# A change to a kernel

A Trainium2 kernel in raw Bass. Each change is traced through the code before it is run; then its result is given, and at the end why.

## The inputs

From the reference program:

~~~python
kernel_name = 'mk_gnn_preln_d1_gnn_r8_fca230'
_drawn_inputs = setup_inputs
def setup_inputs(seed: int=0):
    np.random.seed(seed)
    _w = jnp.asarray
    def _rec_inputs():
        import jax
        import jax.numpy as jnp
        _gk = jax.random.key(seed)
        x = -0.000202 + 1 * jax.random.normal(jax.random.fold_in(_gk, 1), (6250, 64), jnp.float32)
        _s = jax.random.randint(jax.random.fold_in(_gk, 2), (100000,), 0, 6250, jnp.int32)
        _d = jax.random.randint(jax.random.fold_in(_gk, 3), (100000,), 0, 6250, jnp.int32)
        _loop = jnp.arange(6250, dtype=jnp.int32)
        src = jnp.concatenate([_s, _d, _loop])
        dst = jnp.concatenate([_d, _s, _loop])
        _o = jnp.argsort(dst, stable=True)
        src = src[_o]
        dst = dst[_o]
        edge_attr_64 = -5.16925e-05 + 1.00005 * jax.random.normal(jax.random.fold_in(_gk, 11), (206250, 64), jnp.float32)
        return (x, src, dst, edge_attr_64)
    x, src, dst, edge_attr_64 = _rec_inputs()
    def _L0_gnn_setup():
        import jax, jax.numpy as jnp
        import numpy as np
        N_NODES = 12500
        N_EDGES = 200000
        D = 64
        key = jax.random.key(seed)
        ks = jax.random.split(key, 7)
        x = jax.random.normal(ks[0], (N_NODES, D), dtype=jnp.float32)
        edge_index = jax.random.randint(ks[1], (2, N_EDGES), 0, N_NODES, dtype=jnp.int64)
        edge_attr = jax.random.normal(ks[2], (N_EDGES, D), dtype=jnp.float32)
        s = 1.0 / np.sqrt(D)
        W1 = jax.random.normal(ks[3], (D, D), dtype=jnp.float32) * s
        b1 = jnp.zeros((D,), dtype=jnp.float32)
        W2 = jax.random.normal(ks[4], (D, D), dtype=jnp.float32) * s
        b2 = jnp.zeros((D,), dtype=jnp.float32)
        return {'x': x, 'edge_index': edge_index, 'edge_attr': edge_attr, 'W1': W1, 'b1': b1, 'W2': W2, 'b2': b2}
    _L0_gnn_all = _L0_gnn_setup()
    _L0_gnn_in = {k: v for k, v in _L0_gnn_all.items() if k in ('W1', 'b1', 'W2', 'b2')}
    del _L0_gnn_all
    return {'x': x, 'src': src, 'dst': dst, 'edge_attr_64': edge_attr_64, 'L0_gnn_W1': _L0_gnn_in['W1'], 'L0_gnn_b1': _L0_gnn_in['b1'], 'L0_gnn_W2': _L0_gnn_in['W2'], 'L0_gnn_b2': _L0_gnn_in['b2']}
def setup_inputs(seed=0):
    import zlib
    import numpy as np
    out = dict(_drawn_inputs(seed))
    spreads = {'L0_gnn_b1': (0.0, 0.8), 'L0_gnn_b2': (0.0, 0.8)}
    factors = {}
    for name, (base, spread) in spreads.items():
        noise = np.random.default_rng([zlib.crc32(name.encode()), seed]).standard_normal(out[name].shape)
        drawn = base * np.exp(spread * noise) if base else spread * noise
        out[name] = jnp.asarray(drawn.astype(out[name].dtype))
    for name, factor in factors.items():
        out[name] = (out[name] * factor).astype(out[name].dtype)
    return out
~~~

## The kernel

This version passes the check below. Parts that the changes do not touch are left out, as marked.

~~~python
from contextlib import ExitStack
import numpy as np
import concourse.bass as bass
from concourse import mybir
from concourse.alu_op_type import AluOpType as ALU
ACT = mybir.ActivationFunctionType
F32 = mybir.dt.float32
I32 = mybir.dt.int32
AX_X = mybir.AxisListType.X
P = 128
D = 64
EPS = 1e-5
N_NODES = 6250
N_EDGES = 206250
NODES_PER_PART = -(-N_NODES // P)
NODES_PAD = NODES_PER_PART * P
GROUP = 7
N_GROUPS = NODES_PER_PART // GROUP
assert N_GROUPS * GROUP == NODES_PER_PART
TILES_PER_CHUNK = 13
CHUNK = TILES_PER_CHUNK * P
N_CHUNKS = -(-N_EDGES // CHUNK)
EDGES_PAD = N_CHUNKS * CHUNK
SLOTS = 4
PAIR = 2
PAIRS = SLOTS // PAIR
TURNS = N_CHUNKS // SLOTS
assert TURNS * SLOTS == N_CHUNKS
MARGIN = 8
WIN = 64
AGG_COLS = MARGIN + NODES_PAD + WIN
BLOCK = 64
ENDS = 2
SEGMENT_STEPS = 3
N_BLOCKS = NODES_PAD // BLOCK
BANK = 512
TURN_ROWS = (4, GROUP - 4)
TURNS_BESIDE = ((0, 1, 2, 3), (4, 5), (6,), ())
FIRST_HALF = 4
NEAR_CHUNKS, FAR_CHUNKS = slice(0, 3 * SLOTS), slice(3 * SLOTS, N_CHUNKS)
PART = 192
FIRST_PART_TURN = 2
LOOP_PARTS = TURNS - FIRST_PART_TURN
LOOP_NODES = LOOP_PARTS * PART
LAST_NODES = 6048
END_PARTS = ((LOOP_NODES, LAST_NODES), (LAST_NODES, NODES_PAD))
END_COLS = NODES_PAD - LOOP_NODES
PENULT, LAST = LOOP_PARTS, LOOP_PARTS + 1
N_PARTS = LOOP_PARTS + len(END_PARTS)
LAST_CHUNK = -(-LAST_NODES * N_EDGES // (N_NODES * CHUNK)) + 1
assert LOOP_NODES < LAST_NODES and N_CHUNKS - SLOTS < LAST_CHUNK < N_CHUNKS
WEIGHT_LOADS = 6
PE_TILES = (4, 4, 4, 4)
PE_FIRST = (4, 4, 4, 4)
PE_MAX = max(PE_TILES)
PE_TURN = sum(PE_TILES)
CHUNKS_FREE = 2
CANDS_FREE = CHUNKS_FREE * PE_TILES[0]
assert PE_FIRST[-1] == PE_TILES[-1] and PE_MAX >= max(PE_FIRST)
CAND = GROUP
KEY_BLOCKS = N_GROUPS
DVE_BLOCKS = 2
KEYS_BEHIND = 1
POOL_LOW = 3
FIRST_NEAR = 1
NEAR_GROUPS = sum(len(g) for g in TURNS_BESIDE[:FIRST_NEAR + 1])
CAND_BANKS = 4
F16 = mybir.dt.float16
BF16 = mybir.dt.bfloat16
SCALE = 2048.0
assert D ** 0.5 * SCALE < 65504
ROUND = 1.5 * 2.0 ** 23
def pe_tiles(t, u):
    if isinstance(t, int):
        return PE_FIRST[u] if t == 0 else PE_TILES[u]
    return PE_TILES[u]
def pool_tiles(t, u):
    return TILES_PER_CHUNK - pe_tiles(t, u)
def pe_before(t, u, i=0):
    if isinstance(t, int):
        return sum(pe_tiles(c // SLOTS, c % SLOTS) for c in range(t * SLOTS + u)) + i
    return t * PE_TURN + (sum(PE_FIRST) - PE_TURN + sum(PE_TILES[:u]) + i)
def pool_through(t, u):
    if isinstance(t, int):
        return sum(pool_tiles(k, u) for k in range(t + 1))
    return t * pool_tiles(1, u) + pool_tiles(0, u)
def cand_bank(t, u, i):
    if isinstance(t, int) and t == 0:
        return (sum(PE_FIRST[:u]) + i + PE_TURN - sum(PE_FIRST)) % CAND_BANKS
    return (sum(PE_TILES[:u]) + i) % CAND_BANKS
def bank_uses_before(t, u, i):
    if isinstance(t, int):
        used = [pe_before(k // SLOTS, k % SLOTS, j) + 1 for k in range(t * SLOTS + u + 1)
                for j in range(pe_tiles(k // SLOTS, k % SLOTS))
                if (k < t * SLOTS + u or j < i) and cand_bank(k // SLOTS, k % SLOTS, j) == cand_bank(t, u, i)]
        return used[-1] if used else None
    place = sum(PE_TILES[:u]) + i
    same = [q for q in range(place) if q % CAND_BANKS == place % CAND_BANKS]
    if same:
        return pe_before(t, 0, same[-1] + 1)
    return pe_before(t, 0, [q for q in range(PE_TURN) if q % CAND_BANKS == place % CAND_BANKS][-1] + 1 - PE_TURN)
def build(nc, x_rows, x_t, src_t, src_keys, src_cands, dst_t, base_t, edges_t, w1, b1, w2, b2, out):
    h_table = nc.dram_tensor("h_table", [NODES_PAD, D], F32, kind="Internal").ap()
    h_store = h_table.rearrange("(a p b) d -> p a (b d)", a=N_GROUPS, p=P)
    key_table = nc.dram_tensor("key_table", [P, P * PE_MAX], F16, kind="Internal").ap()
    with ExitStack() as ctx:
        def sb(name, shape, dt=F32):
            return ctx.enter_context(nc.sbuf_tensor(name, shape, dt))
        def sem(name):
            return ctx.enter_context(nc.semaphore(name))
# ... lines 111 to 154 left out
        edge_pair = [sb(f"edge_pair{h}", [P, PAIR, TILES_PER_CHUNK, D]) for h in range(PAIRS)]
        idx = [idx_pair[u // PAIR][:, u % PAIR, :] for u in range(SLOTS)]
        edge = [edge_pair[u // PAIR][:, u % PAIR, :, :] for u in range(SLOTS)]
        gath = [sb(f"gath{u}", [P, TILES_PER_CHUNK, D]) for u in range(SLOTS)]
        parts = sb("parts", [P, ENDS, D, TILES_PER_CHUNK])
# ... lines 160 to 163 left out
        key_h = sb("key_h", [P, P * PE_MAX], F16)
        row_pick = sb("row_pick", [P, PAIR, P], F16)
        src_c = sb("src_c", [P, N_CHUNKS, PE_MAX], I32)
        cand_mask = sb("cand_mask", [P, N_CHUNKS * PE_MAX, CAND])
# ... lines 168 to 172 left out
        table_lo = sb("table_lo", [P, KEY_BLOCKS, D, CAND], F16)
        key_pair = [sb(f"key_pair{h}", [P, PAIR, P * PE_MAX], F16) for h in range(PAIRS)]
        key = [key_pair[u // PAIR][:, u % PAIR, :] for u in range(SLOTS)]
        keyhot = [sb(f"keyhot{i}", [P, KEY_BLOCKS, P * PE_MAX], F16) for i in range(2)]
        quot_k = [keyhot[0][:, 2 * i:2 * i + 2, :].rearrange("p a e -> p (a e)").bitcast(F32) for i in range(2)]
# ... lines 178 to 182 left out
        agg = sb("agg", [2 * D, AGG_COLS])
# ... lines 184 to 193 left out
        ps_edge = ctx.enter_context(nc.psum_tensor("ps_edge", [P, 2 * BANK], F32))
        ps = [ctx.enter_context(nc.psum_tensor(f"ps{i}", [P, BANK], F32)) for i in range(2)] + \
            [ps_edge[:, i * BANK:(i + 1) * BANK] for i in range(2)]
        edge_near = ps_edge[:, 0:TILES_PER_CHUNK * D].rearrange("p (r d) -> p r d", d=D)
        ps_cand = [ctx.enter_context(nc.psum_tensor(f"ps_cand{i}", [P, BANK], F32)) for i in range(CAND_BANKS)]
# ... lines 199 to 227 left out
        row_picked = sem("row_picked")
        masks_made = sem("masks_made")
        keys_spread = sem("keys_spread")
        table_hi_made = sem("table_hi_made")
        table_made = sem("table_made")
        key_loaded = [sem(f"key_loaded{h}") for h in range(PAIRS)]
        keyhot_ready = sem("keyhot_ready")
        cands_ready = sem("cands_ready")
        masked = sem("masked")
        selected = sem("selected")
        idx_loaded = [sem(f"idx_loaded{h}") for h in range(PAIRS)]
        edge_loaded = [sem(f"edge_loaded{h}") for h in range(PAIRS)]
        gathered = [sem(f"gathered{u}") for u in range(SLOTS)]
        slot_taken = sem("slot_taken")
        summed = sem("summed")
        edge_copied = sem("edge_copied")
        parted = sem("parted")
        ends_ready = sem("ends_ready")
        key_bias_made = sem("key_bias_made")
        key_distances = sem("key_distances")
        act_hots = sem("act_hots")
        onehot_ready = sem("onehot_ready")
        scattered = sem("scattered")
        accumulated = sem("accumulated")
        g_free = sem("g_free")
        g_idx_loaded = sem("g_idx_loaded")
        g_edge_loaded = sem("g_edge_loaded")
        g_gathered = sem("g_gathered")
        g_summed = sem("g_summed")
        g_msg = sem("g_msg")
        g_begun = sem("g_begun")
        g_onehot = sem("g_onehot")
        g_scattered = sem("g_scattered")
        g_step = sem("g_step")
        g_accumulated = sem("g_accumulated")
        layer1_done = sem("layer1_done")
        z1_ready = sem("z1_ready")
# ... lines 265 to 272 left out
        again_stored = sem("again_stored")
        def gather_rows(u, tiles, signal, released=None):
            for r in range(tiles):
                if released is not None and r in released:
                    nc.gpsimd.wait_ge(cands_ready, released[r])
                nc.gpsimd.indirect_dma_start(
                    out=gath[u][:, r, :], out_offset=None, in_=h_table,
                    in_offset=bass.IndirectOffsetOnAxis(ap=idx[u][:, r:r + 1], axis=0),
                ).then_inc(signal, 16)
        def first(t):
            return isinstance(t, int) and t == 0
        def back(t, u, n):
            turns = (n - u + SLOTS - 1) // SLOTS
            return t - turns, u - n + turns * SLOTS
        def near(t, u):
            return u > 0 or not first(t)
        def iota_grid(n):
            return iota_f[:, 0:n].unsqueeze(1).to_broadcast([P, TILES_PER_CHUNK, n])
        def alone(t, u):
            return isinstance(t, int) and (t, u) == (TURNS - 1, SLOTS - 1)
        def scatter_window(t, u):
            return ps[1][:, 0:WIN] if alone(t, u) else ps[0][:, u % PAIR * WIN:(u % PAIR + 1) * WIN]
        def scatter_ends(u, bank, signal):
            for k in range(ENDS):
                last = nc.tensor.matmul(bank[k * D:(k + 1) * D, :], ends[u][:, k, :], onehot[u][:, k, :],
                                        start=True, stop=True)
            last.then_inc(signal, 1)
        def scatter_strays(bank, signal):
            for r in range(TILES_PER_CHUNK):
                half = slice(r % 2 * D, r % 2 * D + D)
                last = nc.tensor.matmul(bank[half, 0:BLOCK], msg[:, r, :], stray_hot[:, r, :], start=(r < 2),
                                        stop=(r >= TILES_PER_CHUNK - 2))
            last.then_inc(signal, 1)
        def turn_bank(g, k):
            return g % 2 * len(TURN_ROWS) + k
        def centre(engine, g):
            return engine.tensor_tensor(x_a[:, group_rows(g), :], x_a[:, group_rows(g), :],
                                        row_mean[:, group_rows(g)].unsqueeze(2).to_broadcast([P, GROUP, D]),
                                        ALU.subtract)
        def group_rows(g):
            return slice(g * GROUP, (g + 1) * GROUP)
        def first_layer(nodes, n, out, done):
            nc.tensor.matmul(out, w1_sb[:, :], agg[:, bass.ds(nodes + MARGIN, n)], start=True,
                             stop=True).then_inc(done, 1)
        def first_relu(out, bank, ready):
            nc.scalar.activation(out, bank, ACT.Relu, bias=b1_sb[:, 0:1]).then_inc(ready, 1)
        def second_layer(z1, out, done):
            nc.tensor.matmul(out, w2_sb[:, :], z1, start=True, stop=True).then_inc(done, 1)
        def add_residual(out, x, bank, ready):
            nc.vector.scalar_tensor_tensor(out=out, in0=bank, scalar=b2_sb[:, 0:1], in1=x, op0=ALU.add,
                                           op1=ALU.add).then_inc(ready, 1)
        part_bank = [ps[1][0:D, k * PART:(k + 1) * PART] for k in range(2)]
        def end_cols(part):
            start, stop = END_PARTS[part - LOOP_PARTS]
            return slice(start - LOOP_NODES, stop - LOOP_NODES)
        def end_bank(part, layer):
            start, stop = END_PARTS[part - LOOP_PARTS]
            return ps_cand[2 * (part - LOOP_PARTS) + layer][0:D, 0:stop - start]
        def first_end_layer(part, done):
            first_layer(END_PARTS[part - LOOP_PARTS][0], END_PARTS[part - LOOP_PARTS][1] - END_PARTS[part - LOOP_PARTS][0],
                        end_bank(part, 0), done)
        block = ctx.enter_context(nc.Block())
        @block.sync
        def _(sp):
# ... lines 337 to 339 left out
            for h in range(PAIRS):
                sp.dma_start(idx_pair[h][:, :, :], src_t[:, h * PAIR:(h + 1) * PAIR, :]).then_inc(idx_loaded[h], 16)
            for h in range(PAIRS):
                sp.dma_start(edge_pair[h][:, :, :, :], edges_t[:, h * PAIR:(h + 1) * PAIR, :, :]
                             ).then_inc(edge_loaded[h], 16)
            for g in range(N_GROUPS):
                sp.wait_ge(h_ready, g + 1)
# ... lines 347 to 351 left out
            for h in range(1, PAIRS):
                sp.dma_start(key_pair[h][:, :, :].rearrange("p c e -> p (c e)"),
                             key_table[h * PAIR:(h + 1) * PAIR].rearrange("c e -> (c e)").partition_broadcast(P)
                             ).then_inc(key_loaded[h], 16)
            def load_pair(t, h):
                rows = bass.ds(t * SLOTS + h * PAIR, PAIR)
                end = (h + 1) * PAIR
                sp.wait_ge(keyhot_ready, t * SLOTS + (end - SLOTS))
                sp.wait_ge(act_hots, t * SLOTS + (end - SLOTS))
                sp.dma_start(key_pair[h][:, :, :].rearrange("p c e -> p (c e)"),
                             key_table[rows].rearrange("c e -> (c e)").partition_broadcast(P)
                             ).then_inc(key_loaded[h], 16)
                for u in range(h * PAIR, end):
                    sp.wait_ge(gathered[u], 16 * pool_through(t - 1, u) if isinstance(t, int) else
                               t * (16 * pool_tiles(1, u)) + 16 * (pool_tiles(0, u) - pool_tiles(1, u)))
                sp.dma_start(idx_pair[h][:, :, :], src_t[:, rows, :]).then_inc(idx_loaded[h], 16)
                sp.wait_ge(summed, t * SLOTS + end)
                sp.dma_start(edge_pair[h][:, :, :, :], edges_t[:, rows, :, :]).then_inc(edge_loaded[h], 16)
            sp.dma_start(b1_sb[:, :], b1).then_inc(weights_loaded, 16)
            for half in range(2):
# ... lines 372 to 388 left out
            def store_end(part, ready, count, stored):
                sp.wait_ge(ready, count)
                sp.dma_start(out[:, END_PARTS[part - LOOP_PARTS][0]:END_PARTS[part - LOOP_PARTS][1]],
                             end_out[:, end_cols(part)]).then_inc(stored, 16)
# ... lines 393 to 415 left out
        def _(pool):
            nc.gpsimd.iota(iota_i[:, :], [[1, P]], base=0, channel_multiplier=0).then_inc(iota_made, 1)
            nc.gpsimd.iota(iota_p[:, :], [[0, 1]], base=0, channel_multiplier=1).then_inc(iota_made, 1)
            nc.gpsimd.iota(key_iota_i[:, :], [[P, KEY_BLOCKS]], base=0, channel_multiplier=1).then_inc(iota_made, 1)
            part_ends = part_ends_i[:, :].rearrange("p (t u) -> p t u", u=SLOTS)
            nc.gpsimd.iota(part_ends[:, :, 0:1], [[PART, TURNS], [0, 1]], base=-PART, channel_multiplier=0
                           ).then_inc(part_ends_made, 1)
            nc.gpsimd.iota(part_ends[:, :, 1:SLOTS], [[PART, TURNS], [0, SLOTS - 1]], base=0, channel_multiplier=0
                           ).then_inc(part_ends_made, 1)
            for g in range(N_GROUPS):
                pool.wait_ge(mean_ready, g + 1)
                centre(nc.gpsimd, g).then_inc(centred, 1)
            pool.wait_ge(keys_loaded, 16)
            nc.gpsimd.tensor_scalar(quot_k[0], src_k[:, :], 1.0 / CAND, -(CAND // 2) / CAND, ALU.mult,
                                    ALU.add).then_inc(key_step, 1)
            pool.wait_ge(key_step, 1)
            nc.gpsimd.tensor_scalar(quot_k[1], quot_k[0], ROUND, None, ALU.add).then_inc(key_step, 1)
            pool.wait_ge(key_step, 2)
            nc.gpsimd.tensor_scalar(key_h[:, :], quot_k[1], -ROUND, None, ALU.add).then_inc(keys_made, 1)
            pool.wait_ge(h_stored, 16 * N_GROUPS)
            def gather_chunk(t, u):
                pool.wait_ge(idx_loaded[u // PAIR], t * 16 + 16)
                pool.wait_ge(summed, t * SLOTS + (u + 1))
                old_t, old_u = back(t, u, 2)
                n, m = pool_tiles(t, u), pe_tiles(old_t, old_u)
                gather_rows(u, n, gathered[u], {i * n // m: pe_before(old_t, old_u, i) + (1 + CANDS_FREE) for i in range(m)})
            pool.sem_inc(summed, SLOTS)
            pool.sem_inc(cands_ready, CANDS_FREE)
            for t in range(TURNS):
                for u in range(SLOTS):
                    gather_chunk(t, u)
            pool.wait_ge(flag_ready, 1)
            flag = pool.value_load(outside_i[0:1, 0:1], min_val=0, max_val=P)
            with pool.If(flag > 0):
                with pool.Fori(0, N_CHUNKS) as c:
                    pool.wait_ge(g_free, c + 1)
                    pool.wait_ge(g_idx_loaded, c * 16 + 16)
                    pool.sem_inc(slot_taken, 1)
                    gather_rows(0, TILES_PER_CHUNK, g_gathered)
        @block.scalar
        def _(act):
# ... lines 457 to 463 left out
            def mean(g):
                act.wait_ge(dve_sums, g + 1)
                nc.scalar.activation(row_mean[:, group_rows(g)], row_sum[:, group_rows(g)], ACT.Copy,
                                     scale=1.0 / D).then_inc(mean_ready, 1)
            def square(g):
                act.wait_ge(centred, g + 1)
                nc.scalar.activation(x_sq[:, group_rows(g), :], x_a[:, group_rows(g), :], ACT.Square
                                     ).then_inc(squared, 1)
            def deviation(groups):
                j = slice(groups[0] * GROUP, (groups[-1] + 1) * GROUP)
                act.wait_ge(summed_sq, groups[-1] + 1)
                nc.scalar.activation(row_std[:, j], row_ssq[:, j], ACT.Sqrt, bias=eps_col[:, 0:1],
                                     scale=1.0 / D).then_inc(std_ready, 1)
# ... lines 477 to 484 left out
            def spread_keys():
                for u in range(PAIR):
                    act.wait_ge(keys_spread, u + 1)
                    nc.scalar.activation(key[u], ps_cand[CAND_BANKS - 1 - u][:, 0:P * PE_MAX], ACT.Copy
                                         ).then_inc(key_loaded[0], 16 // PAIR)
            for g in range(N_GROUPS):
                act.wait_ge(h_ready, g + 1)
                nc.scalar.activation(table_hi[:, g, :, :], h_a[:, group_rows(g), :].rearrange("p b d -> p d b"),
                                     ACT.Copy, scale=SCALE).then_inc(table_hi_made, 1)
                if g == KEYS_BEHIND:
                    spread_keys()
            def zero_odd_half():
                act.wait_ge(ident_made, 1)
                nc.scalar.activation(agg[D:2 * D, :], iota_f[D:2 * D, 0:1].to_broadcast([D, AGG_COLS]), ACT.Copy,
                                     scale=0.0).then_inc(odd_half_zeroed, 1)
            agg_rows = agg[0:D, MARGIN:MARGIN + NODES_PAD].rearrange("d (a p b) -> d a b p", a=N_GROUPS, b=GROUP)
            def copy_turned(g):
                for k, n in enumerate(TURN_ROWS):
                    b = sum(TURN_ROWS[:k])
                    act.wait_ge(turned, g * len(TURN_ROWS) + k + 1)
                    nc.scalar.activation(agg_rows[:, g, b:b + n, :],
                                         ps[turn_bank(g, k)][0:D, 0:n * P].rearrange("d (b p) -> d b p", p=P),
                                         ACT.Copy).then_inc(turned_copied, 1)
            def copy_edges(t, u):
                act.wait_ge(edge_loaded[u // PAIR], t * 16 + 16)
                nc.scalar.activation(edge_near, edge[u], ACT.Copy).then_inc(edge_copied, 1)
            def compare_keys(t, u):
                n = pe_tiles(t, u) * P
                act.wait_ge(key_loaded[u // PAIR], t * 16 + 16)
                if u >= 2 or not first(t):
                    act.wait_ge(cands_ready, pe_before(*back(t, u, 1)) + CANDS_FREE)
                for a in range(DVE_BLOCKS, KEY_BLOCKS):
                    last = nc.scalar.activation(keyhot[u % 2][:, a, 0:n], key[u][:, P * PE_MAX - n:], ACT.Abs,
                                                bias=key_bias[:, a:a + 1])
                last.then_inc(key_distances, 1)
                act.wait_ge(key_distances, t * SLOTS + u)
                nc.scalar.activation(keyhot[u % 2][:, DVE_BLOCKS:, 0:n], keyhot[u % 2][:, DVE_BLOCKS:, 0:n], ACT.Relu,
                                     bias=hot_bias[:, 0:1], scale=-1.0 / SCALE).then_inc(act_hots, 1)
            def copy_next(t, u):
                act.wait_ge(parted, t * SLOTS + u)
                copy_edges(t, u)
            act.sem_inc(act_hots, 1)
            act.wait_ge(key_bias_made, 1)
            for u in range(SLOTS - 1):
# ... lines 529 to 542 left out
            for t in range(FIRST_PART_TURN, TURNS):
                for u in range(SLOTS):
# ... lines 545 to 547 left out
                    compare_keys(t, u)
                    copy_next(*back(t, u, 1))
            copy_next(TURNS - 1, SLOTS - 1)
            act.wait_ge(layer1_done, PENULT + 1)
# ... lines 552 to 566 left out
        def _(dve):
            steps = [0]
            def then(ins):
                steps[0] += 1
                ins.then_inc(dve_step, 1)
                dve.wait_ge(dve_step, steps[0])
# ... lines 573 to 576 left out
            nc.vector.tensor_copy(key_iota[:, :], key_iota_i[:, :])
            nc.vector.tensor_scalar(key_bias[:, :], key_iota_i[:, :], -1.0, None, ALU.mult).then_inc(key_bias_made, 1)
            nc.vector.tensor_copy(iota_pf[:, :], iota_p[:, :])
            then(nc.vector.tensor_copy(iota_f[:, :], iota_i[:, :]))
            nc.vector.tensor_scalar(ident[:, :], iota_f[:, :], iota_pf[:, 0:1], None,
                                    ALU.is_equal).then_inc(ident_made, 1)
            for u in range(PAIR):
                last = nc.vector.tensor_scalar(row_pick[:, u, :], iota_pf[:, 0:1].to_broadcast([P, P]), float(u), None,
                                               ALU.is_equal)
            last.then_inc(row_picked, 1)
            def quotient(out, steps_of, n):
                then(nc.vector.tensor_scalar(steps_of[0], n, 1.0 / CAND, -(CAND // 2) / CAND, ALU.mult, ALU.add))
                then(nc.vector.tensor_scalar(steps_of[1], steps_of[0], ROUND, None, ALU.add))
                return nc.vector.tensor_scalar(out, steps_of[1], -ROUND, None, ALU.add)
            def compare_keys(t, u):
                n = pe_tiles(t, u) * P
                dve.wait_ge(key_loaded[u // PAIR], t * 16 + 16)
                if u >= 2 or not first(t):
                    dve.wait_ge(cands_ready, pe_before(*back(t, u, 1)) + CANDS_FREE)
                for a in range(KEY_BLOCKS if first(t) and u == 0 else DVE_BLOCKS):
                    last = nc.vector.tensor_scalar(keyhot[u % 2][:, a, 0:n], key[u][:, P * PE_MAX - n:],
                                                   key_iota[:, a:a + 1], 1.0 / SCALE, ALU.is_equal, ALU.mult)
                last.then_inc(keyhot_ready, 1)
            for g in range(N_GROUPS):
                dve.wait_ge(x_loaded[g], 16)
                nc.vector.tensor_reduce(row_sum[:, group_rows(g)], x_a[:, group_rows(g), :], AX_X,
                                        ALU.add).then_inc(dve_sums, 1)
            def square_sums(g):
                dve.wait_ge(squared, g + 1)
                nc.vector.tensor_reduce(row_ssq[:, group_rows(g)], x_sq[:, group_rows(g), :], AX_X,
                                        ALU.add).then_inc(summed_sq, 1)
            def inverse(half, groups):
                j = slice(groups[0] * GROUP, (groups[-1] + 1) * GROUP)
                dve.wait_ge(std_ready, half + 1)
                then(nc.vector.reciprocal(row_rstd[:, j], row_std[:, j]))
            def scaled(g):
                nc.vector.scalar_tensor_tensor(
                    out=h_a[:, group_rows(g), :], in0=x_a[:, group_rows(g), :], scalar=0.0,
                    in1=row_rstd[:, group_rows(g)].unsqueeze(2).to_broadcast([P, GROUP, D]),
                    op0=ALU.max, op1=ALU.mult).then_inc(h_ready, 1)
# ... lines 617 to 635 left out
            def candidate_masks(t):
                n = SLOTS * PE_MAX
                return nc.vector.tensor_tensor(cand_mask[:, bass.ds(t * n, n), :],
                                               cand[:, bass.ds(t * SLOTS, SLOTS), :].rearrange("p c r -> p (c r)").unsqueeze(2)
                                               .to_broadcast([P, n, CAND]),
                                               iota_f[:, 0:CAND].unsqueeze(1).to_broadcast([P, n, CAND]),
                                               ALU.is_equal).then_inc(masks_made, 1)
            def candidate_numbers():
                then(nc.vector.tensor_copy(src_cf[:, :, :], src_c[:, :, :]))
                then(quotient(quot_c0[:, :, :], (quot_c0[:, :, :], quot_c1[:, :, :]), src_cf[:, :, :]))
                then(nc.vector.scalar_tensor_tensor(out=cand[:, :, :], in0=quot_c0[:, :, :], scalar=-float(CAND),
                                                    in1=src_cf[:, :, :], op0=ALU.mult, op1=ALU.add))
            def sides(chunks, k):
                r = k * (TILES_PER_CHUNK - 1)
                then(nc.vector.tensor_tensor(side[:, chunks, k, :], dst_i[:, chunks, :], dst_i[:, chunks, r:r + 1]
                                             .to_broadcast([P, chunks.stop - chunks.start, TILES_PER_CHUNK]),
                                             ALU.is_equal))
            def window_places(chunks):
                then(nc.vector.tensor_tensor(offset[:, chunks, :], dst_i[:, chunks, 0:TILES_PER_CHUNK:TILES_PER_CHUNK - 1],
                                             base_i[:, chunks].unsqueeze(2)
                                             .to_broadcast([P, chunks.stop - chunks.start, ENDS]), ALU.subtract))
                nc.vector.tensor_copy(place[:, chunks, 0], offset[:, chunks, 0])
                then(nc.vector.scalar_tensor_tensor(out=place[:, chunks, 1], in0=side[:, chunks, 0, TILES_PER_CHUNK - 1],
                                                    scalar=0.5, in1=offset[:, chunks, 1], op0=ALU.mult, op1=ALU.add))
            def covered_edges():
                then(nc.vector.tensor_tensor(stray[:, :, :], side[:, :, 0, :], side[:, :, 1, :], ALU.max))
            def least_covered():
                then(nc.vector.tensor_reduce(side_min[:, :], stray[:, :, :], mybir.AxisListType.XY, ALU.min))
            def outside_edges():
# ... lines 665 to 670 left out
                then(nc.vector.tensor_reduce(last_base[:, :], base_f[:, LAST_CHUNK:], AX_X, ALU.min))
                then(nc.vector.tensor_scalar(low[:, :], place_min[:, :], 0.0, None, ALU.is_lt))
                then(nc.vector.scalar_tensor_tensor(out=apart[:, :], in0=side_min[:, :], scalar=1.0,
                                                    in1=low[:, :], op0=ALU.is_lt, op1=ALU.max))
                then(nc.vector.scalar_tensor_tensor(out=outside_0[:, :], in0=place_max[:, :], scalar=float(WIN),
                                                    in1=apart[:, :], op0=ALU.is_ge, op1=ALU.max))
                then(nc.vector.scalar_tensor_tensor(out=outside_1[:, :], in0=least_room[:, :],
                                                    scalar=0.0, in1=outside_0[:, :],
                                                    op0=ALU.is_lt, op1=ALU.max))
                nc.vector.scalar_tensor_tensor(out=outside[:, :], in0=last_base[:, :],
                                               scalar=float(LAST_NODES + MARGIN), in1=outside_1[:, :],
                                               op0=ALU.is_lt, op1=ALU.max).then_inc(outside_ready, 1)
            def combine(t, u, between=None, ready=None):
                c = t * SLOTS + u
                if u > 0 or not first(t):
                    dve.wait_ge(selected, pe_before(t, u))
                dve.wait_ge(masks_made, t + 1)
                for i in range(pe_tiles(t, u)):
                    buf = cand_bank(t, u, i)
                    mask = cand_mask[:, bass.ds(c * PE_MAX + (PE_MAX - pe_tiles(t, u) + i), 1), :]
                    dve.wait_ge(cands_ready, pe_before(t, u, i) + (1 + CANDS_FREE))
                    nc.vector.tensor_tensor(picked[i][:, :, :],
                                            ps_cand[buf][:, 0:D * CAND].rearrange("p (d b) -> p d b", b=CAND),
                                            mask.to_broadcast([P, D, CAND]), ALU.mult).then_inc(masked, 1)
                    if ready is not None:
                        segment_step(i, *ready)
                    dve.wait_ge(masked, pe_before(t, u, i) + 1)
                    nc.vector.tensor_reduce(gath[u][:, pool_tiles(t, u) + i, :], picked[i][:, :, :], AX_X,
                                            ALU.add).then_inc(selected, 1)
                if between is not None:
                    dve.wait_ge(layer2_done, between - (FIRST_PART_TURN - 1))
                    dve.wait_ge(part_loaded, between * 16 - 16 * (FIRST_PART_TURN - 1))
                    add_residual(part_out[:, :], part_x[:, :], part_bank[1], out_ready)
                if ready is not None:
                    for step in range(pe_tiles(t, u), SEGMENT_STEPS):
                        segment_step(step, *ready)
                if u % 2 and not first(t):
                    dve.wait_ge(scattered, c - SLOTS + 1)
                nc.vector.tensor_tensor(onehot[u][:, :, :], iota_f[:, 0:WIN].unsqueeze(1).to_broadcast([P, ENDS, WIN]),
                                        place[:, bass.ds(c, 1), :].rearrange("p c k -> p (c k)").unsqueeze(2)
                                        .to_broadcast([P, ENDS, WIN]),
                                        ALU.is_equal).then_inc(onehot_ready, 1)
            def sum_edges(t, u):
                if near(t, u):
                    dve.wait_ge(edge_copied, t * SLOTS + u)
                else:
                    dve.wait_ge(edge_loaded[u // PAIR], t * 16 + 16)
                dve.wait_ge(gathered[u], 16 * pool_through(t, u) if isinstance(t, int) else
                            t * (16 * pool_tiles(1, u)) + 16 * pool_tiles(0, u))
                dve.wait_ge(selected, pe_before(t, u, pe_tiles(t, u)))
                if u > 0 or not first(t):
                    dve.wait_ge(parted, t * SLOTS + u)
                nc.vector.tensor_tensor(edge_near if near(t, u) else edge_sum, gath[u][:, :, :],
                                        edge_near if near(t, u) else edge[u], ALU.add).then_inc(summed, 1)
            def part_edges(t, u):
                dve.wait_ge(summed, t * SLOTS + (u + 1 + SLOTS))
                if u > 0 or not first(t):
                    dve.wait_ge(ends_ready, t * SLOTS + u)
                for k in range(ENDS):
                    last = nc.vector.scalar_tensor_tensor(
                        out=parts[:, k, :, :], in0=(edge_near if near(t, u) else edge_sum).rearrange("p r d -> p d r"),
                        scalar=0.0,
                        in1=side[:, bass.ds(t * SLOTS + u, 1), k, :].rearrange("p c r -> p (c r)").unsqueeze(1)
                        .to_broadcast([P, D, TILES_PER_CHUNK]), op0=ALU.max, op1=ALU.mult)
                last.then_inc(parted, 1)
            def add_parts(t, u):
                dve.wait_ge(parted, t * SLOTS + u + 1)
                nc.vector.tensor_reduce(ends[u][:, :, :], parts[:, :, :, :], AX_X, ALU.add).then_inc(ends_ready, 1)
            def segment_step(step, t, u):
                if step == 0:
                    sum_edges(t, u)
                elif step == 1:
                    part_edges(t, u)
                elif step == 2:
                    add_parts(t, u)
            def window_base(t, u):
                return dve.value_load(base_i[0:1, bass.ds(t * SLOTS + u, 1)], min_val=0, max_val=N_NODES - 1)
            def accumulate(t, u, base=None, scattered_through=0):
                if base is None:
                    base = window_base(t, u)
                dve.wait_ge(scattered, t * SLOTS + (u + 1 + scattered_through))
                dve.wait_ge(accumulated, t * SLOTS + u + 1)
                window = bass.ds(base + MARGIN, WIN)
                nc.vector.tensor_tensor(agg[:, window], agg[:, window],
                                        scatter_window(t, u), ALU.add).then_inc(accumulated, 1)
            def chunk(t, u, since=2, between=None, late=(6, 5)):
                if since > 0:
                    compare_keys(t, u)
                if u == 0:
                    candidate_masks(t)
                if u % 2:
                    for n in late:
                        accumulate(*back(t, u, n), scattered_through=n - late[-1])
                if since >= 1:
                    combine(*back(t, u, 1), between, back(t, u, 2) if since >= 2 else None)
            dve.wait_ge(meta_loaded, 16 * 3)
            candidate_numbers()
            candidate_masks(0)
            for k in range(ENDS):
                sides(NEAR_CHUNKS, k)
            window_places(NEAR_CHUNKS)
            compare_keys(0, 1)
            combine(0, 0)
            chunk(0, 2, late=())
            chunk(0, 3, late=())
            dve.wait_ge(odd_half_zeroed, 1)
            nc.vector.memset(agg[0:D, 0:MARGIN], 0.0)
            dve.wait_ge(turned_copied, N_GROUPS * len(TURN_ROWS))
            nc.vector.memset(agg[0:D, MARGIN + NODES_PAD:], 0.0).then_inc(accumulated, 1)
            for u in range(SLOTS):
                chunk(1, u, late=(5,) if u == 1 else (6, 5))
                if u < ENDS:
                    sides(FAR_CHUNKS, u)
# ... lines 784 to 791 left out
            for t in range(FIRST_PART_TURN, TURNS):
                for u in range(SLOTS):
                    chunk(t, u, between=t if u == SLOTS - 1 else None)
            combine(TURNS - 1, SLOTS - 1, None, (TURNS - 1, SLOTS - 2))
            accumulate(TURNS - 2, SLOTS - 1, base_before, 1)
            accumulate(TURNS - 1, 0, bases[0])
            for step in range(SEGMENT_STEPS):
                if step == SEGMENT_STEPS - 1:
                    dve.wait_ge(outside_counted, 1)
                    nc.vector.tensor_copy(outside_i[0:1, 0:1], ps_cand[3][0:1, BANK - 1:BANK]).then_inc(flag_ready, 1)
                segment_step(step, TURNS - 1, SLOTS - 1)
            accumulate(TURNS - 1, 1, bases[1], 1)
            accumulate(TURNS - 1, 2, bases[2])
            accumulate(TURNS - 1, 3, bases[3])
            dve.wait_ge(accumulated, 1 + N_CHUNKS)
            dve.wait_ge(layer2_done, PENULT + 1)
            add_residual(end_out[:, end_cols(PENULT)], end_x[:, end_cols(PENULT)], end_bank(PENULT, 1), out_ready)
            dve.wait_ge(flag_ready, 1)
            flag = dve.value_load(outside_i[0:1, 0:1], min_val=0, max_val=P)
            with dve.If(flag > 0):
                dve.wait_ge(out_stored, 16 * LAST)
                nc.vector.tensor_scalar(offset[:, :, :], place[:, :, :], 0.0, None, ALU.is_ge).then_inc(g_step, 1)
                dve.wait_ge(g_step, 1)
                nc.vector.scalar_tensor_tensor(out=offset[:, :, :], in0=place[:, :, :], scalar=float(WIN),
# ... lines 816 to 829 left out
                with dve.Fori(0, N_CHUNKS) as c:
# ... lines 831 to 838 left out
                    with dve.Fori(0, N_BLOCKS) as b:
                        done = c * N_BLOCKS + b
                        dve.wait_ge(g_step, done + c + 8)
                        nc.vector.tensor_tensor(stray_hot, iota_grid(BLOCK),
                                                stray_rel[:, :].unsqueeze(2).to_broadcast([P, TILES_PER_CHUNK, BLOCK]),
                                                ALU.is_equal).then_inc(g_onehot, 1)
                        dve.wait_ge(g_onehot, done + 1)
                        nc.vector.tensor_scalar(stray_rel[:, :], stray_rel[:, :], -float(BLOCK), None,
                                                ALU.add).then_inc(g_step, 1)
                        dve.wait_ge(g_scattered, done + 1)
# ... lines 849 to 860 left out
        def _(pe):
            def turn_h(g):
                pe.wait_ge(ident_made, 1)
                pe.wait_ge(h_ready, g + 1)
                for k, n in enumerate(TURN_ROWS):
                    if g >= 2:
                        pe.wait_ge(turned_copied, (g - 2) * len(TURN_ROWS) + k + 1)
                    for i in range(n):
                        last = nc.tensor.transpose(ps[turn_bank(g, k)][0:D, i * P:(i + 1) * P],
                                                   h_a[:, g * GROUP + sum(TURN_ROWS[:k]) + i, :], ident[:, :])
                    last.then_inc(turned, 1)
            def first_candidates():
                pe.wait_ge(keyhot_ready, 1)
                for a in range(KEY_BLOCKS):
                    pe.wait_ge(table_made, a + 1)
                    for i in range(pe_tiles(0, 0)):
                        for half in (table_hi, table_lo):
                            last = nc.tensor.matmul(ps_cand[cand_bank(0, 0, i)][:, 0:D * CAND],
# ... lines 879 to 884 left out
            def candidates(t, u):
                c = t * SLOTS + u
                pe.wait_ge(keyhot_ready, c + 1)
                pe.wait_ge(act_hots, c + 1)
                for i in range(pe_tiles(t, u)):
                    bank = ps_cand[cand_bank(t, u, i)]
                    uses = bank_uses_before(t, u, i)
                    if uses is not None:
                        pe.wait_ge(masked, uses)
                    for a in range(KEY_BLOCKS):
                        for half in (table_hi, table_lo):
                            last = nc.tensor.matmul(bank[:, 0:D * CAND], keyhot[u % 2][:, a, i * P:(i + 1) * P],
                                                    half[:, a, :, :].rearrange("p d b -> p (d b)"),
                                                    start=(a == 0 and half is table_hi),
                                                    stop=(a == KEY_BLOCKS - 1 and half is table_lo))
                    last.then_inc(cands_ready, 1)
            def scatter_chunk(t, u):
                c = t * SLOTS + u
                pe.wait_ge(onehot_ready, c + 1)
                if u % PAIR and not alone(t, u):
                    pe.wait_ge(accumulated, c + 1)
                pe.wait_ge(ends_ready, c + 1)
                scatter_ends(u, scatter_window(t, u), scattered)
            for g in TURNS_BESIDE[0][:2]:
                turn_h(g)
            pe.wait_ge(row_picked, 1)
            pe.wait_ge(keys_made, 1)
            for u in range(PAIR):
                nc.tensor.matmul(ps_cand[CAND_BANKS - 1 - u][:, 0:P * PE_MAX], row_pick[:, u, :], key_h[:, :],
                                 start=True, stop=True).then_inc(keys_spread, 1)
            first_candidates()
            for g in TURNS_BESIDE[0][2:]:
                turn_h(g)
            for u in range(1, SLOTS):
# ... lines 919 to 923 left out
            def pair(t, u, layer):
                candidates(t, u)
                if layer and u >= PAIR:
                    pe.wait_ge(z1_ready, t - (FIRST_PART_TURN - 1))
                    second_layer(part_z1[:, :], part_bank[1], layer2_done)
                candidates(t, u + 1)
                scatter_chunk(*back(t, u, 3))
                scatter_chunk(*back(t, u, 2))
                if layer and u < PAIR:
                    first_layer(t * PART - FIRST_PART_TURN * PART, PART, part_bank[0], layer1_done)
            for u in range(0, SLOTS, PAIR):
                pair(1, u, False)
            pe.wait_ge(weights_loaded, 16 * WEIGHT_LOADS)
            for t in range(FIRST_PART_TURN, TURNS):
                for u in range(0, SLOTS, PAIR):
                    pair(t, u, True)
            scatter_chunk(TURNS - 1, 1)
            scatter_chunk(TURNS - 1, 2)
            pe.wait_ge(outside_ready, 1)
            pe.wait_ge(masked, pe_before(TURNS, 0))
            nc.tensor.matmul(ps_cand[3][0:1, BANK - 1:BANK], outside[:, :], ones_col[:, :], start=True,
                             stop=True).then_inc(outside_counted, 1)
            pe.wait_ge(accumulated, 1 + LAST_CHUNK)
            first_end_layer(PENULT, layer1_done)
            pe.wait_ge(out_ready, LOOP_PARTS)
# ... lines 949 to 952 left out
            flag = pe.value_load(outside_i[0:1, 0:1], min_val=0, max_val=P)
            pe.wait_ge(accumulated, 1 + N_CHUNKS)
            with pe.If(flag > 0):
                with pe.Fori(0, N_CHUNKS) as c:
# ... lines 957 to 975 left out
def kernel(x, src, dst, edge_attr_64, L0_gnn_W1, L0_gnn_b1, L0_gnn_W2, L0_gnn_b2):
# ... lines 977 to 1005 left out
    args = [nc.dram_tensor(name, a.shape, mybir.dt.from_np(a.dtype), kind="ExternalInput").ap()
            for name, a in arrays.items()]
    args.append(nc.dram_tensor("out", [D, NODES_PAD], F32, kind="ExternalOutput").ap())
# ... lines 1009 to 1012 left out
~~~

## The check

Each version is built for the chip and then run in the instruction-level simulator with its race detector on. The run must end, and the outputs must be finite and agree with the reference within bounds. A version can fail by a data race, a semaphore race, a deadlock, NaN or inf, wrong values, a read of memory that it has not written, or a refusal by the build. The simulator fills memory that was never written with NaN and refuses most reads of bytes that still belong to an earlier tile.

## Change 1, to the kernel above

~~~diff
--- before.py
+++ after.py
@@ -246,7 +246,6 @@
         key_bias_made = sem("key_bias_made")
         key_distances = sem("key_distances")
         act_hots = sem("act_hots")
-        onehot_ready = sem("onehot_ready")
         scattered = sem("scattered")
         accumulated = sem("accumulated")
         g_free = sem("g_free")
@@ -434,7 +433,8 @@
             nc.gpsimd.tensor_scalar(key_h[:, :], quot_k[1], -ROUND, None, ALU.add).then_inc(keys_made, 1)
             pool.wait_ge(h_stored, 16 * N_GROUPS)
             def gather_chunk(t, u):
-                pool.wait_ge(idx_loaded[u // PAIR], t * 16 + 16)
+                if u % PAIR == 0:
+                    pool.wait_ge(idx_loaded[u // PAIR], t * 16 + 16)
                 pool.wait_ge(summed, t * SLOTS + (u + 1))
                 old_t, old_u = back(t, u, 2)
                 n, m = pool_tiles(t, u), pe_tiles(old_t, old_u)
@@ -506,11 +506,13 @@
                                          ps[turn_bank(g, k)][0:D, 0:n * P].rearrange("d (b p) -> d b p", p=P),
                                          ACT.Copy).then_inc(turned_copied, 1)
             def copy_edges(t, u):
-                act.wait_ge(edge_loaded[u // PAIR], t * 16 + 16)
+                if u % PAIR == 0 or first(t):
+                    act.wait_ge(edge_loaded[u // PAIR], t * 16 + 16)
                 nc.scalar.activation(edge_near, edge[u], ACT.Copy).then_inc(edge_copied, 1)
             def compare_keys(t, u):
                 n = pe_tiles(t, u) * P
-                act.wait_ge(key_loaded[u // PAIR], t * 16 + 16)
+                if u % PAIR == 0 or first(t):
+                    act.wait_ge(key_loaded[u // PAIR], t * 16 + 16)
                 if u >= 2 or not first(t):
                     act.wait_ge(cands_ready, pe_before(*back(t, u, 1)) + CANDS_FREE)
                 for a in range(DVE_BLOCKS, KEY_BLOCKS):
@@ -590,7 +592,8 @@
                 return nc.vector.tensor_scalar(out, steps_of[1], -ROUND, None, ALU.add)
             def compare_keys(t, u):
                 n = pe_tiles(t, u) * P
-                dve.wait_ge(key_loaded[u // PAIR], t * 16 + 16)
+                if u % PAIR == 0:
+                    dve.wait_ge(key_loaded[u // PAIR], t * 16 + 16)
                 if u >= 2 or not first(t):
                     dve.wait_ge(cands_ready, pe_before(*back(t, u, 1)) + CANDS_FREE)
                 for a in range(KEY_BLOCKS if first(t) and u == 0 else DVE_BLOCKS):
@@ -684,7 +687,8 @@
                 c = t * SLOTS + u
                 if u > 0 or not first(t):
                     dve.wait_ge(selected, pe_before(t, u))
-                dve.wait_ge(masks_made, t + 1)
+                if u == 0:
+                    dve.wait_ge(masks_made, t + 1)
                 for i in range(pe_tiles(t, u)):
                     buf = cand_bank(t, u, i)
                     mask = cand_mask[:, bass.ds(c * PE_MAX + (PE_MAX - pe_tiles(t, u) + i), 1), :]
@@ -709,7 +713,7 @@
                 nc.vector.tensor_tensor(onehot[u][:, :, :], iota_f[:, 0:WIN].unsqueeze(1).to_broadcast([P, ENDS, WIN]),
                                         place[:, bass.ds(c, 1), :].rearrange("p c k -> p (c k)").unsqueeze(2)
                                         .to_broadcast([P, ENDS, WIN]),
-                                        ALU.is_equal).then_inc(onehot_ready, 1)
+                                        ALU.is_equal)
             def sum_edges(t, u):
                 if near(t, u):
                     dve.wait_ge(edge_copied, t * SLOTS + u)
@@ -717,15 +721,12 @@
                     dve.wait_ge(edge_loaded[u // PAIR], t * 16 + 16)
                 dve.wait_ge(gathered[u], 16 * pool_through(t, u) if isinstance(t, int) else
                             t * (16 * pool_tiles(1, u)) + 16 * pool_tiles(0, u))
-                dve.wait_ge(selected, pe_before(t, u, pe_tiles(t, u)))
-                if u > 0 or not first(t):
-                    dve.wait_ge(parted, t * SLOTS + u)
+                if alone(t, u):
+                    dve.wait_ge(selected, pe_before(t, u, pe_tiles(t, u)))
                 nc.vector.tensor_tensor(edge_near if near(t, u) else edge_sum, gath[u][:, :, :],
                                         edge_near if near(t, u) else edge[u], ALU.add).then_inc(summed, 1)
             def part_edges(t, u):
                 dve.wait_ge(summed, t * SLOTS + (u + 1 + SLOTS))
-                if u > 0 or not first(t):
-                    dve.wait_ge(ends_ready, t * SLOTS + u)
                 for k in range(ENDS):
                     last = nc.vector.scalar_tensor_tensor(
                         out=parts[:, k, :, :], in0=(edge_near if near(t, u) else edge_sum).rearrange("p r d -> p d r"),
@@ -745,11 +746,12 @@
                     add_parts(t, u)
             def window_base(t, u):
                 return dve.value_load(base_i[0:1, bass.ds(t * SLOTS + u, 1)], min_val=0, max_val=N_NODES - 1)
-            def accumulate(t, u, base=None, scattered_through=0):
+            def accumulate(t, u, base=None, scattered_through=0, behind=False):
                 if base is None:
                     base = window_base(t, u)
                 dve.wait_ge(scattered, t * SLOTS + (u + 1 + scattered_through))
-                dve.wait_ge(accumulated, t * SLOTS + u + 1)
+                if u % PAIR == 0 or not behind:
+                    dve.wait_ge(accumulated, t * SLOTS + u + 1)
                 window = bass.ds(base + MARGIN, WIN)
                 nc.vector.tensor_tensor(agg[:, window], agg[:, window],
                                         scatter_window(t, u), ALU.add).then_inc(accumulated, 1)
@@ -760,7 +762,7 @@
                     candidate_masks(t)
                 if u % 2:
                     for n in late:
-                        accumulate(*back(t, u, n), scattered_through=n - late[-1])
+                        accumulate(*back(t, u, n), scattered_through=n - late[-1], behind=True)
                 if since >= 1:
                     combine(*back(t, u, 1), between, back(t, u, 2) if since >= 2 else None)
             dve.wait_ge(meta_loaded, 16 * 3)
@@ -900,7 +902,6 @@
                     last.then_inc(cands_ready, 1)
             def scatter_chunk(t, u):
                 c = t * SLOTS + u
-                pe.wait_ge(onehot_ready, c + 1)
                 if u % PAIR and not alone(t, u):
                     pe.wait_ge(accumulated, c + 1)
                 pe.wait_ge(ends_ready, c + 1)
~~~

### Trace

1. Hunks in order.
 - Semaphore `onehot_ready` is deleted.
 - Pool `gather_chunk`: the `idx_loaded[u // PAIR]` wait stays only for even u.
 - Act `copy_edges` and `compare_keys`: the `edge_loaded` and `key_loaded` waits stay for even u or t = 0.
 - DVE `compare_keys`: the `key_loaded` wait stays for even u only.
 - `combine`: the `masks_made` wait stays at u = 0 only, and the write of `onehot[u]` no longer increments.
 - `sum_edges`: the `selected` wait stays only for `alone`, and the `parted` wait goes. `part_edges`: the `ends_ready` wait goes.
 - `accumulate` gains `behind`; odd u inside `chunk` skips the `accumulated` wait.
 - PE `scatter_chunk`: the `onehot_ready` wait goes.

2. Pool. The order is u = 0, 1, 2, 3 in each turn. At t = 0, u = 0 waits `idx_loaded[0] >= 16`. One DMA fills `idx_pair[0]` for both u = 0 and u = 1, and it signals 16 in full. Slot 1 reads the same landed transfer, later on the same queue. At t = 5 the count is 96, and again one load covers the pair. The reload in `load_pair` waits for `gathered[u]` of both slots, so it cannot start between the gathers of u = 0 and u = 1. u = 2 waits on `idx_loaded[1]`. Nothing is uncovered.

3. Act edge copies. Is edge[1] read before it lands? At t = 0, chunk 0 is not `near`, so (0,1) may be the first copy, and `first(t)` keeps its wait. For t >= 1, `copy_next(*back(t, u, 1))` walks the chunks in order: (t,0) waits `edge_loaded[0] >= 16t+16`, then (t,1) reads the other half of the same DMA. The pair is reloaded only after `summed` has passed both. Some Act calls for turns 0 and 1 are left out. The printed loop is sequential, and `act.wait_ge(key_distances, t * SLOTS + u)` presupposes chunk order.

4. Keys. On Act the t = 0 waits remain; for t >= 1, slot 0 precedes slot 1 and slot 2 precedes slot 3. On DVE, `compare_keys(0, 1)` has lost its wait. `key[0]` and `key[1]` come from two Act copies that increment by 8 each, so 16 requires both. `compare_keys(0, 0)` waits for 16. Its call is on unprinted lines, but PE needs `keyhot_ready >= 1` for chunk 0 and `c + 1 = 2` for chunk 1. The printed (0,1) call supplies only one increment, and the `KEY_BLOCKS if first(t) and u == 0` branch exists for a (0,0) call. For that call to come first is consistent with `first_candidates`, which waits for 1. Reload of `key_pair[h]` waits `keyhot_ready` and `act_hots` through the end of the pair. Covered.

5. Masks. `candidate_masks(0)` gives 1 and `combine(0, 0)` waits 1. `chunk(1, 0)` issues masks(1), giving 2, and then runs `combine(0, 3)`, which reads turn 0's masks, already waited for. `chunk(1, 1)` runs `combine(1, 0)`, which waits 2. Combines (1,1) to (1,3) follow it on DVE. The last turn has the same shape, ending with `combine(TURNS-1, 3)`. The mask read after each write is behind a real wait.

6. Does `ends_ready` stand in for `onehot_ready`? `onehot[u]` of chunk c is written at the end of `combine(c)`. `add_parts(c)` is step 2 inside `combine(c+1)`, or in the closing segment loop for the last chunk. So the onehot write is always issued earlier on DVE. Issue alone proves nothing, so completion needs evidence. After onehot(c), `combine(c+1)` issues its i = 0 product with `masked`, `sum_edges(c)` with `summed`, and `part_edges(c)` with `parted`, each waited for before `add_parts(c)` starts. The Trainium skill's PSUM page calls the VectorE queue strict FIFO; the VectorE page's stale-read warning concerns a directly following reader. The kernel also signals groups with one increment, as in `last.then_inc(keyhot_ready, 1)` after several writes read by PE. PE therefore sees onehot(c) complete at `ends_ready >= c+1`. First trip: onehot(0) in `combine(0, 0)`, add_parts(0) in `combine(0, 1)`.

7. Overwrite of `onehot[u]`. For odd u, `dve.wait_ge(scattered, c - SLOTS + 1)` stays. For even c, `combine(c)` runs in chunk c+1, after `accumulate(c-4)`, which waits `scattered >= c-3`. For c = 8 that is `scattered >= 5`, and scatter 4 was the last reader of the slot. In the t = 1 opening, `combine(1, 0)` follows `accumulate(0, 0)`, with `scattered >= 1`. This is intact.

8. `selected` in `sum_edges(c)`: rows 9 to 12 of `gath[u]` come from the reduces of `combine(c)`. `sum_edges(c)` runs inside `combine(c+1)`, which opens with `dve.wait_ge(selected, pe_before(t, u))`. For c = 5 that is pe_before(1,2) = 24, and the deleted value pe_before(1,1,4) is 20+4 = 24: the same number. The last chunk has no following combine, and `alone` retains its wait.

9. `parted` in `sum_edges(c)`: it guarded the overwrite of `edge_near` while part_edges(c-1) reads it. `add_parts(c-1)`, issued at i = 2 of `combine(c)`, waits `parted >= c`, exactly the deleted value. DVE has already passed that. Act's copy into `edge_near` still waits `parted >= c` in `copy_next`, and DVE waits `edge_copied >= c`, so the PSUM banks are handed over in turn.

10. `ends_ready` in `part_edges(c)`: could `parts` be overwritten while add_parts(c-1) still reads it? add_parts(c-1) is issued at i = 2, before the i = 2 and i = 3 reduces of `combine(c)`. The opening of `combine(c+1)` waits for those reduces through `selected`. For the final chunk the wait kept under `alone` does this. The wait on `summed` for sum_edges(c) adds a second barrier. The read is over.

11. `accumulate` with `behind=True`. `late=(6, 5)` at u = 1 gives (t-2, 3) then (t-1, 0); at u = 3 it gives (t-1, 1) then (t-1, 2). The odd one comes first, without a wait. The even one waits `accumulated >= c'+1`, which needs the odd one just before it, so the back-to-back read after write is guarded. Does the odd one see the previous even update? Take chunk (2,1): accumulate chunks 3 and 4; chunk (2,3): chunk 5 with no wait. Between them `combine(2, 0)` and `combine(2, 1)` issue products and reduces and wait on their `masked` and `selected`, all later in the FIFO than accumulate 4. Agg is settled. The first late call is (0,0), even, and waits `accumulated >= 1` for the memset. The closing calls use `behind=False`.

12. PE reuse of the `ps[0]` windows still depends on `pe.wait_ge(accumulated, c + 1)` for odd u and on the unchanged `scattered` thresholds, so bank access by PE and DVE keeps its alternation. No wait threshold changed, so deleting waits can add no cycle. Each counter keeps its incrementing sources, and `summed` still receives Pool's 4 before any Pool wait on it. A use of `onehot_ready` on an unprinted line cannot be excluded; the printed uses are all gone.

13. Weighing: every deleted wait is repeated by an equal or later wait of the same queue, or implied by a later completion on the same engine. The riskiest access is PE's read of `onehot[u]`, closed by `pe.wait_ge(ends_ready, c + 1)` with add_parts(c) issued behind waited-for DVE work. What doubt remains is how the race detector credits an unsignalled write through a later increment, which the passing kernel already depends on. The forecast is a pass.

Verdict before the run: it passes the check (chance of passing: 94 in 100).

### Result

The version passed the check.

## Why change 1 passed

A near version failed with a data race:

~~~text
RaceCondition: Single-core race (core 0)
READ(agg) without proper synchronization with prior op WRITE(agg) which is DVE instruction #156, but this READ is only synchronized with DVE instructions through #153.
Prior Instruction I-6735 : DVE TensorTensor out=[dt.float32@agg_set:R[DVE_tmp_6740][[6344, 128], [1, 64]]] in=[dt.float32@agg_set:R[DVE_tmp_6740][[6344, 128], [1, 64]], dt.float32@ps0_set+64:[[512, 128], [1, 64]]] op=AluOpType.add  update:S[accumulated]++1
[cut]
~~~

From that version to this one:

~~~diff
--- before.py
+++ after.py
@@ -751,5 +751,5 @@
                     base = window_base(t, u)
                 dve.wait_ge(scattered, t * SLOTS + (u + 1 + scattered_through))
-                if u % PAIR or not behind:
+                if u % PAIR == 0 or not behind:
                     dve.wait_ge(accumulated, t * SLOTS + u + 1)
                 window = bass.ds(base + MARGIN, WIN)
~~~

The weakest place is `accumulate`, a read-modify-write of `agg` at register-held windows. With `late=(6, 5)`, `chunk(2, 1)` adds chunk 3 and then chunk 4 with only waits and a `value_load` of the window base printed between them, and no other DVE tensor instruction.

The even one follows directly. `if u % PAIR == 0 or not behind:` keeps its `accumulated` wait, at 5 for chunk 4: the memset's 1 plus chunks 0 to 3.

The odd one needs no wait of its own. For odd c other than the last chunk, PE runs `pe.wait_ge(accumulated, c + 1)` before scattering, so the `scattered` wait in `accumulate` already implies chunk c-1 was added. The waited-for DVE work of two combines also lies between.

The near version had `if u % PAIR or not behind:`, which keeps the odd wait and drops the even one. Its message names an unsynchronised READ of `agg` after a DVE add that reads `ps0_set+64`. That is the second window, so the writer is an odd chunk. The reader is not named; it is likely the even add right behind it. PE's scatter of an even chunk has no `accumulated` wait, so nothing else covered it.

The deciding rule is that on DVE a same-engine read after write needs a wait that covers the write, or an explicit drain. The message shows it, and the skill's VectorE page reports stale reads without one.

On a chip. No chip run of this version is shown, and a pass in the simulator leaves that open.

The trace in hindsight. The forecast was right, and step 11 decided it: odd add first, even add waiting for `accumulated >= c'+1`.

Recounted: 24 on both sides in step 8, chunks 3, 4 and 5 in step 11, `scattered >= 5` for c = 8 in step 7.

Step 11 closes the odd add by DVE work alone and omits the stronger path through PE's `accumulated` wait before odd scatters. Step 13 ranks `onehot` as riskiest, while the near run failed on `agg`.

Steps 3 and 4 lean on left-out calls, notably DVE `compare_keys(0, 0)`. Step 12 leaves open an unprinted use of `onehot_ready`. The pass settles those for the simulator, along with step 13's doubt about crediting the `onehot` write through a later increment.

To carry over. When a change drops a same-engine completion wait for one parity of a repeated read-modify-write, list the calls in issue order and keep the wait on the call that directly follows another. For the other call, find the wait, here through PE's scatter, that already implies the earlier update.
